# A change to a kernel

A Trainium2 kernel in raw Bass. Each change is traced through the code before it is run; then its result is given, and at the end why.

## The inputs

The reference program's inputs, by name, type and shape:

~~~text
L0_attn_x: float32 [4, 2048, 256]
L0_attn_weight_qkv: float32 [256, 768]
L0_attn_out_w: float32 [256, 256]
L0_attn_out_b: float32 [256]
L0_ffn_W_r: float32 [256, 256]
L0_ffn_W_k: float32 [256, 256]
L0_ffn_W_v: float32 [256, 256]
L0_ffn_mu_r: float32 [256]
L0_ffn_mu_k: float32 [256]
~~~

## The kernel

This version passes the check below. Parts that the changes do not touch are left out, as marked.

~~~python
from contextlib import ExitStack
import concourse.bass as bass
from concourse import mybir
F32 = mybir.dt.float32
F32R = mybir.dt.float32r
F16 = mybir.dt.float16
ALU = mybir.AluOpType
ACT = mybir.ActivationFunctionType
AX = mybir.AxisListType
P = 128
BLK = 512
EPS = 1e-5
LN2 = 0.6931471805599453
def sandwich(nc, x, w_qkv, out_w, out_b, w_r, w_k, w_v, mu_r, mu_k, out):
    NB, N, D = x.shape
    LOW = D // 4
    HALVES = D // P
# ... lines 18 to 21 left out
    RT = 2
    ROWS = RT * P
    UNITS = RT * NC
    PER = N // ROWS
    H = NB * PER
# ... lines 27 to 34 left out
    MIX_EXP = 11
# ... lines 36 to 47 left out
    Y_HIGH = 31
    Y_LOW = 31
    PROJECT = 33
    ATTEND = 33
    ATT_RSQRT = 34
    ATT_NORM = 34
    RESIDUAL = 35
# ... lines 55 to 80 stand in the diff
    FOLD_AT, WEIGHTS_AT, VAL_AT, PEAKS_AT, PEAKS_TURN_AT, DIAGONAL_AT, SPREAD_AT, TOPS_AT = 3, 5, 6, 8, 11, 12, 15, 16
    W_HIGH_AT, W_LOW_AT = (17, 19), (18, 20)
    SLOTS = UNITS * (H - 1) + STORE + 1
    DRAIN = H - 1
    xb = x.rearrange("b (j t p) d -> b j p t d", p=P, t=NT)
    xh = x.rearrange("b (j t p) d -> (b j) p t d", p=P, t=RT)
    oh = out.rearrange("b (j t p) d -> (b j) p t d", p=P, t=RT)
    ctx = ExitStack()
    with ctx:
        def sb(name, shape, dt=F32):
            return ctx.enter_context(nc.sbuf_tensor(name, shape, dt))
        def sem(name):
            return ctx.enter_context(nc.semaphore(name))
# ... lines 94 to 98 left out
        wt_hi = sb("wt_hi", [P, 4, HALVES, D], F16)
        wt_lo = sb("wt_lo", [P, 4, HALVES, D], F16)
        qk_hi = sb("qk_hi", [P, HALVES, D], F16)
        qk_lo = sb("qk_lo", [P, HALVES, D], F16)
        bias_row = sb("bias_row", [P, D])
        mu = sb("mu", [P, 2, HALVES])
        minus_half = sb("minus_half", [P, NT])
        eps = sb("eps", [P, RT])
        zeros = sb("zeros", [P, RT])
        MU, ROW_0, ROW_1 = 4, 5, 6
        PEAKS = 7
# ... lines 110 to 112 left out
        top = sb("top", [P, PEAKS])
        inv_top = sb("inv_top", [P, PEAKS])
        weight_scale_of = sb("weight_scale_of", [P, 4])
        row_square = sb("row_square", [P, 1])
        inv_row = sb("inv_row", [P, 1])
        inv_row_mix = sb("inv_row_mix", [P, 1])
        key_part = sb("key_part", [P, 1])
# ... lines 120 to 126 stand in the diff
        w_sum = sb("w_sum", [P, 1])
        w_inv = sb("w_inv", [P, 1])
        w_scale = sb("w_scale", [P, 1])
        kappa = sb("kappa", [P, 1])
        minus_kappa = sb("minus_kappa", [P, 1])
        xs = sb("xs", [P, 2, NT, D])
        planes = sb("planes", [P, 2, NKT, 3, P], F16)
        turned = sb("turned", [P, 2, NKT, 3, P], F16)
# ... lines 135 to 138 left out
        q_hi = sb("q_hi", [P, 2, HALVES, ROWS], F16)
        q_lo = sb("q_lo", [P, 2, HALVES, ROWS], F16)
        probs = sb("probs", [P, 2, RT, N])
        p_hi = sb("p_hi", [P, 2, N], F16)
        p_lo = sb("p_lo", [P, 2, N], F16)
        pt_hi = sb("pt_hi", [P, 2, NKT, ROWS], F16)
        pt_lo = sb("pt_lo", [P, 2, NKT, ROWS], F16)
# ... lines 146 to 151 left out
        y_hi = sb("y_hi", [P, HALVES, ROWS], F16)
        y_lo = sb("y_lo", [P, HALVES, ROWS], F16)
        x_res = sb("x_res", [P, 2, RT, D])
        att = sb("att", [P, 2, RT, D])
# ... lines 156 to 163 left out
        rst = sb("rst", [P, RT, 6])
        rmv = sb("rmv", [P, RT, 2])
        rvar = sb("rvar", [P, RT])
        rrstd = sb("rrstd", [P, RT])
        gst = sb("gst", [P, RT, 6])
        gmv = sb("gmv", [P, RT, 2])
        gvar = sb("gvar", [P, RT])
# ... lines 171 to 176 stand in the diff
        xm_hi = sb("xm_hi", [P, 2, HALVES, ROWS], F16)
        xm_lo = sb("xm_lo", [P, 2, HALVES, ROWS], F16)
        rec = sb("rec", [P, RT, D])
        relu = sb("relu", [P, HALVES, ROWS])
        square = sb("square", [P, HALVES, ROWS])
        sq_hi = sb("sq_hi", [P, HALVES, ROWS], F16)
        sq_lo = sb("sq_lo", [P, HALVES, ROWS], F16)
# ... lines 184 to 186 left out
        QUERY_BANK = TURN_BANK = M[0]
# ... lines 188 to 191 left out
        def pair(ap):
            return ap.rearrange("p (t d) -> p t d", t=2)
        def folded(tile):
            return tile[:, :, :] if tile is relu else pair(tile[:, :])
        def unit(h, u):
            return (u % RT, u // RT) if h == 0 else divmod(u, NC)
        def at(k, offset):
            h, rest = divmod(k - offset, UNITS)
            return h if rest == 0 and 0 <= h < H else None
        def begun(k, offset):
            return min(max((k - offset) // UNITS + 1, 0), H)
# ... lines 203 to 218 left out
        ident_zero = sem("ident_zero"); ident_made = sem("ident_made"); consts_made = sem("consts_made")
        w_half_made = sem("w_half_made"); w_rounded = sem("w_rounded"); w_turned = sem("w_turned")
        w_copied = sem("w_copied"); qk_multiplied = sem("qk_multiplied"); out_multiplied = sem("out_multiplied")
        peak_made = sem("peak_made"); peak_summed = sem("peak_summed"); sum_kept = sem("sum_kept")
        w_inv_made = sem("w_inv_made"); w_scale_made = sem("w_scale_made"); kappa_made = sem("kappa_made")
        qk_hi_made = sem("qk_hi_made"); qk_lo_made = sem("qk_lo_made")
        val_kept = sem("val_kept"); row_norms = sem("row_norms"); peaks_made = sem("peaks_made")
# ... lines 226 to 232 stand in the diff
        pre_stats = sem("pre_stats"); pre_moments = sem("pre_moments"); pre_eps = sem("pre_eps")
        pre_rstd = sem("pre_rstd"); pre_normed = sem("pre_normed")
        plane_hi_made = sem("plane_hi_made"); plane_lo_made = sem("plane_lo_made")
        xt_in = [sem(f"xt_in{i}") for i in range(NC)]
        q_done = sem("q_done"); q_hi_made = sem("q_hi_made"); q_lo_made = sem("q_lo_made")
        s_done = sem("s_done"); s_copied = sem("s_copied"); max_made = sem("max_made"); bias_made = sem("bias_made")
        exp_made = sem("exp_made"); p_hi_made = sem("p_hi_made"); p_lo_made = sem("p_lo_made")
        pt_in = [sem(f"pt_in{i}") for i in range(RT)]
        pv_done = sem("pv_done"); y_hi_made = sem("y_hi_made"); y_lo_made = sem("y_lo_made")
        inv_made = sem("inv_made"); o_done = sem("o_done"); att_made = sem("att_made")
        res_in = [sem(f"res_in{i}") for i in range(2)]
        stored = [sem(f"stored{i}") for i in range(2)]
        a_stats = sem("a_stats"); a_moments = sem("a_moments"); a_eps_added = sem("a_eps_added")
        a_mean_turned = sem("a_mean_turned"); a_rstd_made = sem("a_rstd_made"); a_shift_made = sem("a_shift_made")
# ... lines 247 to 252 stand in the diff
        key_done = sem("key_done"); relu_made = sem("relu_made"); sq_made = sem("sq_made"); sq_hi_made = sem("sq_hi_made")
        sq_lo_made = sem("sq_lo_made")
        rec_done = sem("rec_done"); rec_made = sem("rec_made")
        val_done = sem("val_done"); gated_made = sem("gated_made")
        g_stats = sem("g_stats"); g_moments = sem("g_moments"); g_eps_added = sem("g_eps_added")
        g_mean_turned = sem("g_mean_turned"); g_rstd_made = sem("g_rstd_made"); g_shift_made = sem("g_shift_made")
# ... lines 259 to 262 left out
        stage_w = f32(pt_lo[:, 1].rearrange("p k q -> p (k q)")).rearrange("p (w h c) -> p w h c", w=4, h=HALVES)
        w_half = rec.rearrange("p t d -> p (t d)").bitcast(F16)[:, 0:3 * D]
        turned_w = res.rearrange("p i t c -> p (i t c)").rearrange("p (w h c) -> p w h c", w=4, h=HALVES)
# ... lines 266 to 269 left out
        first = [xs[:, 0], xs[:, 1], gate.rearrange("p i t d -> p (i t) d"), att.rearrange("p i t d -> p (i t) d")]
# ... lines 271 to 275 left out
        def _(sp):
            def load_x(n):
                b, i = divmod(n, NJ)
                to, done = rows_of(n), x_in[n % NJ]
                sp.dma_start(to[:, :, 0:LOW], xb[b, i, :, :, D - LOW:D]).then_inc(done, 16)
                sp.dma_start(to[:, :, LOW:2 * LOW], xb[b, i, :, :, 0:LOW]).then_inc(done, 16)
                sp.dma_start(to[:, :, 2 * LOW:D], xb[b, i, :, :, LOW:D - LOW]).then_inc(done, 16)
            def reload_x(n):
                sp.wait_ge(plane_lo_made, NJ if n < NJ + 2 else n - 1)
                load_x(n)
            def load_qkv(cols, done):
                sp.dma_start(stage_qkv[0][0:LOW, cols], w_qkv[D - LOW:D, cols]).then_inc(done, 16)
                sp.dma_start(stage_qkv[0][LOW:P, cols], w_qkv[0:LOW, cols]).then_inc(done, 16)
                sp.dma_start(stage_qkv[1][:, cols], w_qkv[LOW:D - LOW, cols]).then_inc(done, 16)
            def turn_planes(n):
                b, i = divmod(n, NJ)
                kts = slice(i * NT, (i + 1) * NT)
                if b >= 2 and i == 0:
                    sp.wait_ge(s_done, (b - 1) * PER * UNITS)
                sp.wait_ge(plane_lo_made, n + 1)
                sp.dma_start_transpose(turned[:, b % 2, kts].rearrange("p k l t -> p (k l) t"),
                                       planes[:, b % 2, kts].rearrange("p k l d -> p (k l d)")).then_inc(xt_in[i], 16)
            def turn_probs(h, t):
                a, cols = h % 2, slice(t * P, (t + 1) * P)
                if h == 1 and t == 0:
                    sp.wait_ge(w_turned, 7)
                if h >= 2 and t == 0:
                    sp.wait_ge(pv_done, h - 1)
                sp.wait_ge(p_hi_made, h * RT + t + 1)
# ... lines 305 to 310 stand in the diff
                sp.dma_start(x_res[:, h % 2], xh[h]).then_inc(res_in[h % 2], 16)
            def store(h):
                sp.wait_ge(out_made, (h + 1) * RT)
                sp.dma_start(oh[h], gate[:, h % 2]).then_inc(stored[h % 2], 16)
            def load_weight(i):
                sp.dma_start(stage_w[:, i], STAGED[i].rearrange("(h p) c -> p h c", p=P)).then_inc(vo_in if i == 0 else w_in, 16)
# ... lines 317 to 324 left out
            load_weight(2)
            load_weight(3)
            turn_planes(2)
            turn_planes(3)
            sp.dma_start(bias_row[:, :], out_b.rearrange("(a n) -> a n", a=1).broadcast_to([P, D])).then_inc(vec_in, 16)
            for i, m in enumerate((mu_r, mu_k)):
# ... lines 331 to 336 stand in the diff
                if (n := prep(k, PREP_TURN)) is not None:
                    turn_planes(n)
                if (n := prep(k, PREP_LOAD)) is not None:
                    reload_x(n)
                if (h := at(k, STORE)) is not None:
                    store(h)
                if (h := at(k, LOAD_RES)) is not None:
                    load_residual(h)
            for i in range(2):
                sp.wait_ge(stored[i], H // 2 * 16)
        @block.gpsimd
        def _(pool):
            pool.memset(ident[:, :], 0.0).then_inc(ident_zero, 1)
            pool.memset(minus_half[:, :], -0.5).then_inc(consts_made, 1)
            pool.memset(eps[:, :], EPS).then_inc(consts_made, 1)
# ... lines 352 to 356 left out
            pool.memset(xt[:, 0, :, 0:1], 0.0).then_inc(carried, 1)
            pool.wait_ge(consts_made, 3)
            def pre_rsqrt(n):
                i = n % 2
                pool.wait_ge(pre_moments, (n + 1) * NT)
                pool.tensor_scalar(pvar[:, i, :], pmv[:, i, :, 1], EPS, 2.0 ** (-2 * X_EXP), ALU.add,
                                   ALU.mult).then_inc(pre_eps, 1)
                pool.wait_ge(pre_eps, n + 1)
                pool.tensor_tensor(prstd[:, i, :], pvar[:, i, :], minus_half[:, :], ALU.pow).then_inc(pre_rstd, 1)
            def scales():
                pool.wait_ge(top_made, 1)
                pool.tensor_tensor(row_square[:, :], top[:, ROW_0:ROW_0 + 1], top[:, ROW_1:ROW_1 + 1],
                                   ALU.add).then_inc(row_square_made, 1)
# ... lines 370 to 377 stand in the diff
                pool.tensor_tensor(inv_row_mix[:, :], inv_row[:, :], inv_top[:, MU:MU + 1], ALU.mult).then_inc(parts_made, 1)
                pool.wait_ge(parts_made, 3)
                pool.tensor_scalar(rec_scale[:, :], rec_part[:, :], 2.0 ** (-1 - MIX_EXP - W_EXP), 0.0, ALU.mult,
                                   ALU.add).then_inc(scales_made, 1)
                pool.tensor_scalar(key_scale[:, :], key_part[:, :], 2.0 ** (3 - MIX_EXP - W_EXP), 0.0, ALU.mult,
                                   ALU.add).then_inc(scales_made, 1)
                pool.tensor_tensor(feed_scale[:, 0:1], inv_row_mix[:, :], inv_row_mix[:, :], ALU.mult).then_inc(feed_part_made, 1)
                pool.wait_ge(feed_part_made, 1)
                pool.tensor_tensor(feed_scale[:, 1:2], feed_scale[:, 0:1], inv_top[:, VAL:VAL + 1],
                                   ALU.mult).then_inc(feed_part_made, 1)
                pool.wait_ge(feed_part_made, 2)
                pool.tensor_tensor(feed_scale[:, 0:1], feed_scale[:, 1:2], feed_scale[:, 1:2], ALU.mult).then_inc(feed_part_made, 1)
                pool.wait_ge(feed_part_made, 3)
                for t in range(RT):
                    pool.tensor_scalar(gate_eps[:, t:t + 1], feed_scale[:, 0:1], EPS * 2.0 ** (2 * (7 + W_EXP)), 0.0, ALU.mult,
                                       ALU.add).then_inc(scales_made, 1)
            def att_rsqrt(h):
                pool.wait_ge(a_moments, (h + 1) * RT)
                pool.tensor_tensor(avar[:, :], amv[:, :, 1], eps[:, :], ALU.add).then_inc(a_eps_added, 1)
                if h < DRAIN:
                    pool.tensor_tensor(aminus[:, :], zeros[:, :], amv[:, :, 0], ALU.subtract).then_inc(a_mean_turned, 1)
                pool.wait_ge(a_eps_added, h + 1)
                pool.tensor_tensor(arstd[:, :], avar[:, :], minus_half[:, 0:RT], ALU.pow).then_inc(a_rstd_made, 1)
                if h < DRAIN:
                    pool.wait_ge(a_rstd_made, h + 1)
                    pool.wait_ge(a_mean_turned, h + 1)
# ... lines 404 to 410 stand in the diff
                pool.wait_ge(g_moments, (h + 1) * RT)
                if h == 0:
                    pool.wait_ge(scales_made, 3 + RT)
                pool.tensor_tensor(gvar[:, :], gmv[:, :, 1], gate_eps[:, :], ALU.add).then_inc(g_eps_added, 1)
                if h < DRAIN:
                    pool.tensor_tensor(gminus[:, :], zeros[:, :], gmv[:, :, 0], ALU.subtract).then_inc(g_mean_turned, 1)
                pool.wait_ge(g_eps_added, h + 1)
                pool.tensor_tensor(grstd[:, :], gvar[:, :], minus_half[:, 0:RT], ALU.pow).then_inc(g_rstd_made, 1)
                if h < DRAIN:
                    pool.wait_ge(g_rstd_made, h + 1)
                    pool.wait_ge(g_mean_turned, h + 1)
                    pool.tensor_tensor(gshift[:, :], gminus[:, :], grstd[:, :], ALU.mult).then_inc(g_shift_made, 1)
            def add_attention(h):
                pool.wait_ge(res_in[h % 2], (h // 2 + 1) * 16)
                if h >= 4:
                    pool.wait_ge(out_made, (h - 3) * RT)
                for t in range(RT):
# ... lines 428 to 433 stand in the diff
                pool.tensor_tensor(diff[:, :, :], xt[:, h % 2, :, 1:ROWS + 1], xt[:, h % 2, :, 0:ROWS],
                                   ALU.subtract).then_inc(diff_made, 1)
            def carry(h):
                if h + 1 == H:
                    return
                if h >= 1:
                    pool.wait_ge(mixed_made, h * 4)
                if (h + 1) % PER == 0:
# ... lines 442 to 451 stand in the diff
                pool.tensor_tensor(sq_lo[:, :, :], square[:, :, :], sq_hi[:, :, :], ALU.subtract).then_inc(sq_lo_made, 1)
            def finish(h):
                for t in range(RT):
                    pool.wait_ge(g_normed, h * RT + t + 1)
                    pool.tensor_tensor(gate[:, h % 2, t, :], gate[:, h % 2, t, :], res[:, h % 4, t, :],
                                       ALU.add).then_inc(out_made, 1)
            def planes_low(n):
                pool.wait_ge(plane_hi_made, n + 1)
                pool.tensor_tensor(planes[:, 0, n * NT:(n + 1) * NT, 2, :], rows_of(n)[:, :, P:D],
                                   planes[:, 0, n * NT:(n + 1) * NT, 1, :], ALU.subtract).then_inc(plane_lo_made, 1)
# ... lines 462 to 468 left out
            for k in range(SLOTS):
                if k == TOPS_AT + 1:
                    scales()
                if (h := at(k, SQUARE_LOW)) is not None and h < DRAIN:
                    squares_low(h)
                if (h := at(k, GATE_RSQRT)) is not None:
                    gate_rsqrt(h)
                if (h := at(k, ATT_RSQRT)) is not None:
                    att_rsqrt(h)
                if (h := at(k, RES_RSQRT)) is not None:
# ... lines 479 to 490 stand in the diff
                    finish(h)
        @block.scalar
        def _(act):
            def copy(out_, in_, scale=1.0):
                return act.activation(out_, in_, ACT.Copy, scale=scale)
            def round_weights(i, cols, loaded, loads):
                act.wait_ge(loaded, loads * 16)
                copy(w_half[:, cols], stage_qkv[0][:, cols]).then_inc(w_half_made, 1)
                act.wait_ge(w_half_made, i + 1)
                copy(stage_qkv[0][:, cols], w_half[:, cols]).then_inc(w_rounded, 1)
            def weight_turned(i, scale=1.0):
                act.wait_ge(w_turned, i + 1)
                copy(turned_w[:, i], pair(TURN_BANKS[i][:, :]), scale).then_inc(w_copied, 1)
            def row_norms_of():
                act.wait_ge(w_in, (len(STAGED) - 1) * 16)
                for e in range(HALVES):
                    act.activation(square[:, e, :], stage_w[:, KEY, e], ACT.Square,
                                   accum_out=peaks[:, ROW_0 + e:ROW_0 + e + 1]).then_inc(row_norms, 1)
            def keep_val():
                act.wait_ge(w_turned, 7)
                copy(relu[:, :, :], pair(TURN_BANKS[6][:, :])).then_inc(val_kept, 1)
            def weight_high(i):
                w, from_ = WEIGHTS[i]
                act.wait_ge(weight_scale_made, 1)
                act.activation(wt_hi[:, w], folded(from_), ACT.Identity,
                               scale=weight_scale_of[:, w:w + 1]).then_inc(w_hi_made, 1)
            def qk_high():
                act.wait_ge(w_scale_made, 1)
                act.activation(qk_hi[:, :, :], pair(QK_BANK[:, :]), ACT.Identity, scale=w_scale[:, 0:1]).then_inc(qk_hi_made, 1)
            def planes_high(n):
# ... lines 521 to 524 left out
                copy(planes[:, b % 2, i * NT:(i + 1) * NT, 0:2, :],
                     rows_of(n).rearrange("p t (l d) -> p t l d", l=2)).then_inc(plane_hi_made, 1)
            def query_high(h):
# ... lines 528 to 530 left out
                copy(q_hi[:, h % 2], pair(QUERY_BANK[:, :]), 2.0 ** -Q_EXP).then_inc(q_hi_made, 1)
            def exponents(h, t):
# ... lines 533 to 535 left out
                act.activation(probs[:, h % 2, t, :], probs[:, h % 2, t, :], ACT.Exp, bias=exp_bias[:, t:t + 1],
                               scale=kappa[:, 0:1], accum_out=row_sum[:, h % 4, t:t + 1]).then_inc(exp_made, 1)
            def probs_high(h, t):
# ... lines 539 to 541 left out
                copy(p_hi[:, t, :], probs[:, h % 2, t, :]).then_inc(p_hi_made, 1)
            def attended_high(h):
                act.wait_ge(pv_done, h + 1)
                if h >= 1:
                    act.wait_ge(o_done, h)
                copy(y_hi[:, :, :], pair(Y[h % 2][:, :]), 2.0 ** -(P_EXP + X_EXP)).then_inc(y_hi_made, 1)
            def attention_norm(h):
                act.wait_ge(a_shift_made, h + 1)
# ... lines 550 to 570 stand in the diff
                    act.wait_ge(gated_made, h)
                act.activation(rec[:, :, :], pair(REC_BANK[:, :]), ACT.Tanh,
                               scale=rec_scale[:, 0:1]).then_inc(rec_made, 1)
            def squares(h):
                act.wait_ge(key_done, h + 1)
                act.activation(relu[:, :, :], pair(KEY_BANK[:, :]), ACT.Relu).then_inc(relu_made, 1)
# ... lines 577 to 579 left out
                act.activation(square[:, :, :], relu[:, :, :], ACT.Square, scale=key_scale[:, 0:1]).then_inc(sq_made, 1)
                act.activation(sq_hi[:, :, :], relu[:, :, :], ACT.Square, scale=key_scale[:, 0:1]).then_inc(sq_hi_made, 1)
            def gate_norm(h):
                act.wait_ge(g_shift_made, h + 1)
                for t in range(RT):
                    act.activation(gate[:, h % 2, t, :], gate[:, h % 2, t, :], ACT.Identity, bias=gshift[:, t:t + 1],
                                   scale=grstd[:, t:t + 1]).then_inc(g_normed, 1)
# ... lines 587 to 597 left out
            planes_high(3)
            for k in range(SLOTS):
                if (h := at(k, Y_HIGH)) is not None:
                    attended_high(h)
                if (ht := exp_at(k, FIRST_EXP, EXP)) is not None:
                    exponents(*ht)
                if (ht := exp_at(k, FIRST_HIGH, HIGH)) is not None:
# ... lines 605 to 618 stand in the diff
                    gate_norm(h)
                if (n := prep(k, PREP_HIGH)) is not None:
                    planes_high(n)
                if k == VAL_AT:
                    row_norms_of()
                    keep_val()
                for i in range(2):
# ... lines 626 to 629 left out
        def _(dve):
# ... lines 631 to 641 left out
            def pre_norm(n):
                i = n % 2
                dve.wait_ge(pre_rstd, n + 1)
                for t in range(NT):
                    o = rows_of(n)[:, t, :]
                    dve.tensor_scalar(o, o, pmv[:, i, t, 0:1], prstd[:, i, t:t + 1],
                                      ALU.subtract, ALU.mult).then_inc(pre_normed, 1)
            def planes_low(n):
# ... lines 650 to 652 left out
                dve.tensor_tensor(planes[:, b % 2, kts, 2, :], rows_of(n)[:, :, P:D], planes[:, b % 2, kts, 1, :],
                                  ALU.subtract).then_inc(plane_lo_made, 1)
# ... lines 655 to 657 left out
            def weight_factors():
# ... lines 659 to 662 left out
                dve.tensor_scalar(kappa[:, :], w_sum[:, :], SCALE * 2.0 ** -22, None, ALU.mult).then_inc(kappa_made, 1)
                dve.tensor_scalar(minus_kappa[:, :], w_sum[:, :], -SCALE * 2.0 ** -22, None, ALU.mult).then_inc(kappa_made, 1)
                dve.wait_ge(w_inv_made, 1)
                dve.tensor_scalar(w_scale[:, :], w_inv[:, :], 2.0 ** A_EXP, None, ALU.mult).then_inc(w_scale_made, 1)
            def qk_low():
                dve.wait_ge(qk_hi_made, 1)
                dve.scalar_tensor_tensor(out=qk_lo[:, :, :], in0=pair(QK_BANK[:, :]), scalar=w_scale[:, 0:1],
                                         in1=qk_hi[:, :, :], op0=ALU.mult, op1=ALU.subtract).then_inc(qk_lo_made, 1)
            def weight_low(i):
                w, from_ = WEIGHTS[i]
                dve.wait_ge(w_hi_made, i + 1)
                dve.scalar_tensor_tensor(out=wt_lo[:, w], in0=folded(from_), scalar=weight_scale_of[:, w:w + 1],
                                         in1=wt_hi[:, w], op0=ALU.mult, op1=ALU.subtract).then_inc(w_lo_made, 1)
            def peaks_of():
                dve.wait_ge(w_in, (len(STAGED) - 1) * 16)
                dve.wait_ge(vec_in, (1 + 2 * HALVES) * 16)
                dve.tensor_reduce(peaks[:, KEY:VAL + 1], stage_w[:, KEY:VAL + 1].rearrange("p w h c -> p w (h c)"), AX.X,
                                  ALU.max, apply_absolute_value=True).then_inc(peaks_made, 1)
                dve.tensor_reduce(peaks[:, MU:MU + 1], mu.rearrange("p i h -> p (i h)"), AX.X, ALU.max,
# ... lines 682 to 685 left out
            def diagonal_of_peaks():
# ... lines 687 to 689 left out
                dve.tensor_scalar(peak_diag[:, :], ident[0:PEAKS, 0:PEAKS], peak_of[:, 0:1], None, ALU.mult).then_inc(diag_made, 1)
            def tops():
                dve.wait_ge(peaks_spread, 1)
                dve.tensor_scalar(top[:, :], PEAKS_BANK[:, 0:PEAKS], LEAST, None, ALU.max).then_inc(mix_top_made, 1)
                dve.wait_ge(mix_top_made, 1)
                dve.tensor_scalar(top[:, MU:MU + 1], top[:, MU:MU + 1], 1.0, None, ALU.add).then_inc(top_made, 1)
                dve.wait_ge(top_made, 1)
                dve.reciprocal(inv_top[:, :], top[:, :]).then_inc(inv_top_made, 1)
                dve.wait_ge(inv_top_made, 1)
                dve.tensor_scalar(weight_scale_of[:, :], inv_top[:, OUT:VAL + 1], 2.0 ** W_EXP, None,
                                  ALU.mult).then_inc(weight_scale_made, 1)
            def query_low(h):
                dve.wait_ge(q_hi_made, h + 1)
                dve.scalar_tensor_tensor(out=q_lo[:, h % 2], in0=pair(QUERY_BANK[:, :]), scalar=2.0 ** -Q_EXP,
                                         in1=q_hi[:, h % 2], op0=ALU.mult, op1=ALU.subtract).then_inc(q_lo_made, 1)
            def score_out(k):
# ... lines 706 to 710 left out
                dve.tensor_scalar(probs[:, h % 2, t, c * BLK:(c + 1) * BLK], S[k % RING][:, :], 1.0, None, ALU.mult, ALU.max,
# ... lines 712 to 714 left out
            def row_bias(h, t, k):
                n = h * RT + t + 1
                dve.wait_ge(s_copied, k + 1)
                dve.tensor_scalar(max_copy[:, t, :], chunk_max[:, t, :], 1.0, None, ALU.mult, ALU.max,
                                  accum_out=row_max[:, t:t + 1]).then_inc(max_made, 1)
                dve.wait_ge(max_made, n)
                dve.tensor_scalar(exp_bias[:, t:t + 1], row_max[:, t:t + 1], minus_kappa[:, 0:1], P_EXP * LN2,
                                  ALU.mult, ALU.add).then_inc(bias_made, 1)
            def probs_low(h, t):
                dve.wait_ge(p_hi_made, h * RT + t + 1)
                dve.tensor_tensor(p_lo[:, t, :], probs[:, h % 2, t, :], p_hi[:, t, :], ALU.subtract).then_inc(p_lo_made, 1)
            def attended_low(h):
                dve.wait_ge(y_hi_made, h + 1)
                dve.scalar_tensor_tensor(out=y_lo[:, :, :], in0=pair(Y[h % 2][:, :]), scalar=2.0 ** -(P_EXP + X_EXP),
                                         in1=y_hi[:, :, :], op0=ALU.mult, op1=ALU.subtract).then_inc(y_lo_made, 1)
            def inverse_sums(h):
# ... lines 731 to 733 left out
                dve.tensor_scalar(inv_sum[:, h % 4, :], inv_sum[:, h % 4, :], top[:, OUT:OUT + 1], None,
                                  ALU.mult).then_inc(inv_made, 1)
            def attention(h):
                dve.wait_ge(inv_made, h + 1)
                dve.wait_ge(o_done, h + 1)
                for t in range(RT):
                    dve.scalar_tensor_tensor(out=att[:, h % 2, t, :], in0=OUT_BANK[:, t * D:(t + 1) * D],
                                             scalar=inv_sum[:, h % 4, t:t + 1], in1=bias_row[:, :],
                                             op0=ALU.mult, op1=ALU.add).then_inc(att_made, 1)
            def attention_stats(h):
                for t in range(RT):
                    dve.wait_ge(att_made, h * RT + t + 1)
                    dve.bn_stats(ast[:, t, :], att[:, h % 2, t, :]).then_inc(a_stats, 1)
# ... lines 747 to 750 left out
            def residual_stats(h):
# ... lines 752 to 756 left out
                for t in range(RT):
                    dve.bn_aggr(rmv[:, t, :], rst[:, t, :]).then_inc(r_moments, 1)
            def mix_in(h):
                dve.wait_ge(r_rstd_made, h + 1)
                for t in range(RT):
                    dve.tensor_scalar(att[:, h % 2, t, :], res[:, h % 4, t, :], rmv[:, t, 0:1], rrstd[:, t:t + 1],
                                      ALU.subtract, ALU.mult).then_inc(mix_in_made, 1)
            def mix(h, i):
                dve.wait_ge(diff_made, h + 1)
                if h >= 1:
                    dve.wait_ge(xm_lo_made, h * 2)
                for e in range(HALVES):
                    dve.scalar_tensor_tensor(out=mixed[:, i, e, :], in0=diff[:, e, :], scalar=mu[:, i, e:e + 1],
                                             in1=xt[:, h % 2, e, 0:ROWS], op0=ALU.mult, op1=ALU.add).then_inc(mixed_made, 1)
            def gated(h):
# ... lines 772 to 775 left out
                dve.scalar_tensor_tensor(out=gate[:, h % 2], in0=rec[:, :, :], scalar=1.0, in1=pair(FEED_BANK[:, :]),
                                         op0=ALU.add, op1=ALU.mult).then_inc(gated_made, 1)
# ... lines 778 to 785 left out
            def add_attention(h):
                dve.wait_ge(res_in[h % 2], (h // 2 + 1) * 16)
                if h >= 4:
                    dve.wait_ge(out_made, (h - 3) * RT)
                for t in range(RT):
                    dve.wait_ge(att_normed, h * RT + t + 1)
                    dve.tensor_tensor(res[:, h % 4, t, :], x_res[:, h % 2, t, :], att[:, h % 2, t, :],
                                       ALU.add).then_inc(res_made, 1)
# ... lines 794 to 805 stand in the diff
                dve.tensor_tensor(sq_lo[:, :, :], square[:, :, :], sq_hi[:, :, :], ALU.subtract).then_inc(sq_lo_made, 1)
            def finish(h):
                for t in range(RT):
                    dve.wait_ge(g_normed, h * RT + t + 1)
                    dve.tensor_tensor(gate[:, h % 2, t, :], gate[:, h % 2, t, :], res[:, h % 4, t, :],
                                       ALU.add).then_inc(out_made, 1)
            def attention_norm(h):
                dve.wait_ge(a_rstd_made, h + 1)
                for t in range(RT):
                    o = att[:, h % 2, t, :]
                    dve.tensor_scalar(o, o, amv[:, t, 0:1], arstd[:, t:t + 1], ALU.subtract, ALU.mult).then_inc(att_normed, 1)
            def gate_norm(h):
                dve.wait_ge(g_rstd_made, h + 1)
                for t in range(RT):
                    o = gate[:, h % 2, t, :]
                    dve.tensor_scalar(o, o, gmv[:, t, 0:1], grstd[:, t:t + 1], ALU.subtract, ALU.mult).then_inc(g_normed, 1)
# ... lines 822 to 839 left out
            for k in range(SLOTS):
                if k < H * UNITS:
# ... lines 842 to 844 left out
                if (ht := exp_at(k, FIRST_LOWER, LOWER)) is not None:
                    probs_low(*ht)
                if (h := at(k, ATTEND)) is not None:
                    attention(h)
                    attention_stats(h)
                if (h := at(k, ATT_NORM)) is not None and h >= DRAIN:
# ... lines 851 to 860 stand in the diff
                    gated(h)
                if (h := at(k, GATE_STATS)) is not None:
                    gated_stats(h)
                if (h := at(k, GATE_NORM)) is not None and h >= DRAIN:
                    gate_norm(h)
                if (h := at(k, FINISH)) is not None and h >= DRAIN:
# ... lines 867 to 869 left out
                for i in range(2):
                    if (h := at(k, MIX[i])) is not None:
                        mix(h, i)
                if (h := at(k, MIX_IN)) is not None:
                    mix_in(h)
# ... lines 875 to 896 left out
        def _(pe):
# ... lines 898 to 901 left out
            def queries(h):
# ... lines 903 to 906 left out
                for m in range(HALVES):
                    cols = slice(m * P, (m + 1) * P)
                    to = pair(QUERY_BANK[:, :])[:, m, :]
# ... lines 910 to 915 left out
            def scores(k):
# ... lines 917 to 919 left out
                if u == 0:
                    pe.wait_ge(q_lo_made, h + 1)
# ... lines 922 to 933 left out
            def attend(h, kt):
# ... lines 935 to 944 left out
                to = pair(Y[h % 2][:, :])
# ... lines 946 to 955 left out
            def by_rows(to, a_hi, a_lo, w, done):
                for t in range(RT):
                    rows = slice(t * P, (t + 1) * P)
                    for e in range(HALVES):
                        mm = three(to[:, t * D:(t + 1) * D], a_hi[:, e, rows], a_lo[:, e, rows],
                                   wt_hi[:, w, e, :], wt_lo[:, w, e, :], e == 0, e == HALVES - 1)
                mm.then_inc(done, 1)
            def project_out(h, k):
                pe.wait_ge(y_lo_made, h + 1)
                if h == 0:
                    pe.wait_ge(w_lo_made, len(WEIGHTS))
                if h >= 1:
                    pe.wait_ge(att_made, h * RT)
# ... lines 969 to 977 stand in the diff
                                          att[:, h % 2, t, e * P:(e + 1) * P], ident[:, :])
                mm.then_inc(mix_in_turned, 1)
            def receptance(h):
                pe.wait_ge(xm_lo_made, h * 2 + 1)
                if h >= 1:
                    pe.wait_ge(gated_made, h)
                by_rows(REC_BANK, xm_hi[:, 0], xm_lo[:, 0], REC, rec_done)
            def mix_keys(h, k):
                pe.wait_ge(xm_lo_made, h * 2 + 2)
                pe.wait_ge(att_made, RT * begun(k, PROJECT))
                for m in range(HALVES):
                    cols = slice(m * P, (m + 1) * P)
                    for e in range(HALVES):
                        mm = three(pair(KEY_BANK[:, :])[:, m, :], wt_hi[:, KEY, e, cols], wt_lo[:, KEY, e, cols],
                                   xm_hi[:, 1, e, :], xm_lo[:, 1, e, :], e == 0, e == HALVES - 1)
# ... lines 993 to 997 left out
            sources = [[stage_qkv[e][:, w * D:(w + 1) * D] for e in range(HALVES)] for w in range(3)]
            sources += [[stage_w[:, w, e] for e in range(HALVES)] for w in range(4)]
            def turn_weight(i):
                for h in range(HALVES):
                    for e in range(HALVES):
# ... lines 1003 to 1005 left out
            def multiply_weights(a, b, to, done):
                pe.wait_ge(w_copied, b + 1)
                for e in range(HALVES):
                    for h in range(HALVES):
                        mm = pe.matmul(to[:, e * D:(e + 1) * D], turned_w[:, a, h, e * P:(e + 1) * P],
                                       turned_w[:, b, h, :], start=h == 0, stop=h == HALVES - 1)
# ... lines 1012 to 1023 left out
            queries(0)
            for k in range(SLOTS):
                if k < H * UNITS:
                    scores(k)
                for v in range(UNITS):
                    if (h := at(k, VALUES + v)) is not None:
                        for kt in range(STEPS * v, STEPS * (v + 1)):
# ... lines 1031 to 1038 stand in the diff
                    mix_keys(h, k)
                if (h := at(k, FEED)) is not None:
# ... lines 1041 to 1048 stand in the diff
                if k == WEIGHTS_AT:
                    pe.wait_ge(w_in, (len(STAGED) - 1) * 16)
                    for i in range(4, 7):
                        turn_weight(i)
                if k == PEAKS_TURN_AT:
                    pe.wait_ge(peaks_made, 3)
                    pe.wait_ge(row_norms, HALVES)
# ... lines 1056 to 1078 left out
~~~

## The check

Each version is built for the chip and then run in the instruction-level simulator with its race detector on. The run must end, and the outputs must be finite and agree with the reference within bounds. A version can fail by a data race, a semaphore race, a deadlock, NaN or inf, wrong values, a read of memory that it has not written, or a refusal by the build. The simulator fills memory that was never written with NaN and refuses most reads of bytes that still belong to an earlier tile.

## Change 1, to the kernel above

~~~diff
--- before.py
+++ after.py
@@ -55,26 +55,29 @@
     RES_STATS = 36
     RES_RSQRT = 39
     MIX_IN = 39
+    MIX_HIGH = 40
+    MIX_LOW = 41
+    TURN_MIX = 42
     TURN = 41
     XT = 41
-    DIFF = 41
-    MIX = (44, 45)
-    SPLIT = 47
-    SPLIT_LOW = 47
-    RECEPT = 50
-    KEYS = 50
-    RECEPT_OUT = 53
-    SQUARE = 52
-    SQUARE_LOW = 52
-    FEED = 55
-    GATE = 55
-    GATE_STATS = 56
-    GATE_RSQRT = 56
-    GATE_NORM = 57
-    FINISH = 58
-    STORE = 63
+    DIFF = 45
+    MIX = (48, 50)
+    SPLIT = (49, 51)
+    SPLIT_LOW = (50, 52)
+    RECEPT = 53
+    KEYS = 54
+    RECEPT_OUT = 54
+    SQUARE = 55
+    SQUARE_LOW = 56
+    FEED = 58
+    GATE = 60
+    GATE_STATS = 61
+    GATE_RSQRT = 62
+    GATE_NORM = 62
+    FINISH = 63
+    STORE = 65
     QUERY = -6
-    Q_HIGH = -6
+    Q_HIGH = -5
     Q_LOW = -3
     PREP, PREP_EVERY = 18, 12
     PREP_LOAD, PREP_STATS, PREP_RSQRT, PREP_NORM, PREP_HIGH, PREP_LOWER, PREP_TURN = -8, 0, 1, 2, 4, 6, 7
@@ -120,7 +123,7 @@
         key_scale = sb("key_scale", [P, 1])
         rec_part = sb("rec_part", [P, 1])
         rec_scale = sb("rec_scale", [P, 1])
-        mix_scale = sb("mix_scale", [P, 1])
+        mix_shrink = sb("mix_shrink", [P, 2])
         feed_scale = sb("feed_scale", [P, 2])
         gate_eps = sb("gate_eps", [P, RT])
         w_peak = sb("w_peak", [P, 1])
@@ -171,6 +174,8 @@
         gminus = sb("gminus", [P, RT])
         grstd = sb("grstd", [P, RT])
         gshift = sb("gshift", [P, RT])
+        mx = sb("mx", [P, 2, RT, HALVES, P], F16)
+        mxt = sb("mxt", [P, 2, RT, HALVES, P], F16)
         xt = sb("xt", [P, 2, HALVES, ROWS + 1])
         diff = sb("diff", [P, HALVES, ROWS])
         mixed = sb("mixed", [P, 2, HALVES, ROWS])
@@ -226,7 +231,7 @@
         peaks_turned = sem("peaks_turned"); peak_kept = sem("peak_kept"); diag_made = sem("diag_made")
         peaks_spread = sem("peaks_spread"); top_made = sem("top_made"); mix_top_made = sem("mix_top_made")
         inv_top_made = sem("inv_top_made"); weight_scale_made = sem("weight_scale_made")
-        row_square_made = sem("row_square_made"); inv_row_made = sem("inv_row_made"); parts_made = sem("parts_made")
+        row_square_made = sem("row_square_made"); inv_row_made = sem("inv_row_made"); mix_part_made = sem("mix_part_made"); parts_made = sem("parts_made")
         scales_made = sem("scales_made"); feed_part_made = sem("feed_part_made"); sum_inverted = sem("sum_inverted")
         w_hi_made = sem("w_hi_made"); w_lo_made = sem("w_lo_made")
         x_in = [sem(f"x_in{i}") for i in range(NJ)]
@@ -247,6 +252,7 @@
         att_normed = sem("att_normed"); res_made = sem("res_made")
         r_stats = sem("r_stats"); r_moments = sem("r_moments"); r_eps_added = sem("r_eps_added")
         r_rstd_made = sem("r_rstd_made"); mix_in_made = sem("mix_in_made")
+        mix_hi_made = sem("mix_hi_made"); mix_lo_made = sem("mix_lo_made"); mix_in = sem("mix_in")
         mix_in_turned = sem("mix_in_turned"); xt_made = sem("xt_made"); carried = sem("carried")
         diff_made = sem("diff_made"); mixed_made = sem("mixed_made"); xm_hi_made = sem("xm_hi_made")
         xm_lo_made = sem("xm_lo_made")
@@ -305,6 +311,13 @@
                 sp.dma_start_transpose(pt_hi[:, a, :, cols], p_hi[:, t, :]).then_inc(pt_in[t], 16)
                 sp.wait_ge(p_lo_made, h * RT + t + 1)
                 sp.dma_start_transpose(pt_lo[:, a, :, cols], p_lo[:, t, :]).then_inc(pt_in[t], 16)
+            def turn_mix(h):
+                if h >= 1:
+                    sp.wait_ge(xt_made, h)
+                sp.wait_ge(mix_hi_made, h + 1)
+                sp.wait_ge(mix_lo_made, h + 1)
+                sp.dma_start_transpose(mxt.rearrange("p l t e r -> p (l t e) r"),
+                                       mx.rearrange("p l t e d -> p (l t e d)")).then_inc(mix_in, 16)
             def load_residual(h):
                 if h >= 2:
                     sp.wait_ge(res_made, (h - 1) * RT)
@@ -331,6 +344,8 @@
                 for h in range(HALVES):
                     sp.dma_start(mu[:, i, h:h + 1], m[h * P:(h + 1) * P].rearrange("(p a) -> p a", a=1)).then_inc(vec_in, 16)
             for k in range(SLOTS):
+                if (h := at(k, TURN_MIX)) is not None and h < DRAIN:
+                    turn_mix(h)
                 for t in range(RT):
                     if (h := at(k, TURN_P[t])) is not None:
                         turn_probs(h, t)
@@ -370,8 +385,10 @@
                 pool.wait_ge(row_square_made, 1)
                 pool.tensor_tensor(inv_row[:, :], row_square[:, :], minus_half[:, 0:1], ALU.pow).then_inc(inv_row_made, 1)
                 pool.wait_ge(inv_top_made, 1)
-                pool.tensor_scalar(mix_scale[:, :], inv_top[:, MU:MU + 1], 2.0 ** MIX_EXP, 0.0, ALU.mult,
-                                   ALU.add).then_inc(scales_made, 1)
+                pool.tensor_scalar(mix_shrink[:, 0:1], top[:, MU:MU + 1], 2.0 ** -MIX_EXP, 0.0, ALU.mult,
+                                   ALU.add).then_inc(mix_part_made, 1)
+                pool.wait_ge(mix_part_made, 1)
+                pool.tensor_tensor(mix_shrink[:, 1:2], mix_shrink[:, 0:1], mix_shrink[:, 0:1], ALU.mult).then_inc(scales_made, 1)
                 pool.tensor_tensor(rec_part[:, :], top[:, REC:REC + 1], top[:, MU:MU + 1], ALU.mult).then_inc(parts_made, 1)
                 pool.wait_ge(inv_row_made, 1)
                 pool.tensor_tensor(key_part[:, :], top[:, KEY:KEY + 1], inv_row[:, :], ALU.mult).then_inc(parts_made, 1)
@@ -404,7 +421,9 @@
                     pool.tensor_tensor(ashift[:, :], aminus[:, :], arstd[:, :], ALU.mult).then_inc(a_shift_made, 1)
             def res_rsqrt(h):
                 pool.wait_ge(r_moments, (h + 1) * RT)
-                pool.tensor_tensor(rvar[:, :], rmv[:, :, 1], eps[:, :], ALU.add).then_inc(r_eps_added, 1)
+                if h == 0:
+                    pool.wait_ge(scales_made, 3 + RT)
+                pool.tensor_scalar(rvar[:, :], rmv[:, :, 1], EPS, mix_shrink[:, 1:2], ALU.add, ALU.mult).then_inc(r_eps_added, 1)
                 pool.wait_ge(r_eps_added, h + 1)
                 pool.tensor_tensor(rrstd[:, :], rvar[:, :], minus_half[:, 0:RT], ALU.pow).then_inc(r_rstd_made, 1)
             def gate_rsqrt(h):
@@ -428,6 +447,19 @@
                     pool.wait_ge(att_normed, h * RT + t + 1)
                     pool.tensor_tensor(res[:, h % 4, t, :], x_res[:, h % 2, t, :], att[:, h % 2, t, :],
                                        ALU.add).then_inc(res_made, 1)
+            def mix_low(h):
+                if h >= 1:
+                    pool.wait_ge(mix_in, 16 * h)
+                pool.wait_ge(mix_hi_made, h + 1)
+                pool.tensor_tensor(mx[:, 1], att[:, h % 2].rearrange("p t (e d) -> p t e d", e=HALVES), mx[:, 0],
+                                   ALU.subtract).then_inc(mix_lo_made, 1)
+            def mix_in_sum(h):
+                pool.wait_ge(mix_in, 16 * (h + 1))
+                if h >= 2:
+                    pool.wait_ge(mixed_made, (h - 1) * 4)
+                    pool.wait_ge(carried, h)
+                pool.tensor_tensor(xt[:, h % 2, :, 1:ROWS + 1].rearrange("p e (t r) -> p t e r", t=RT), mxt[:, 0], mxt[:, 1],
+                                   ALU.add).then_inc(xt_made, 1)
             def differences(h):
                 pool.wait_ge(xt_made, h + 1)
                 pool.wait_ge(carried, h + 1)
@@ -442,10 +474,9 @@
                     pool.memset(xt[:, (h + 1) % 2, :, 0:1], 0.0).then_inc(carried, 1)
                 else:
                     pool.tensor_copy(xt[:, (h + 1) % 2, :, 0:1], xt[:, h % 2, :, ROWS:ROWS + 1]).then_inc(carried, 1)
-            def split_low(h):
-                for i in range(2):
-                    pool.wait_ge(xm_hi_made, h * 2 + i + 1)
-                    pool.tensor_tensor(xm_lo[:, i], mixed[:, i], xm_hi[:, i], ALU.subtract).then_inc(xm_lo_made, 1)
+            def split_low(h, i):
+                pool.wait_ge(xm_hi_made, h * 2 + i + 1)
+                pool.tensor_tensor(xm_lo[:, i], mixed[:, i], xm_hi[:, i], ALU.subtract).then_inc(xm_lo_made, 1)
             def squares_low(h):
                 pool.wait_ge(sq_made, h + 1)
                 pool.wait_ge(sq_hi_made, h + 1)
@@ -479,12 +510,16 @@
                     res_rsqrt(h)
                 if (h := at(k, RESIDUAL)) is not None and h < DRAIN:
                     add_attention(h)
+                if (h := at(k, MIX_LOW)) is not None and h < DRAIN:
+                    mix_low(h)
                 if (h := at(k, DIFF)) is not None:
                     if h < DRAIN:
+                        mix_in_sum(h)
                         differences(h)
                     carry(h)
-                if (h := at(k, SPLIT_LOW)) is not None and h < DRAIN:
-                    split_low(h)
+                for i in range(2):
+                    if (h := at(k, SPLIT_LOW[i])) is not None and h < DRAIN:
+                        split_low(h, i)
                 if (n := prep(k, PREP_RSQRT)) is not None:
                     pre_rsqrt(n)
                 if (h := at(k, FINISH)) is not None and h < DRAIN:
@@ -550,21 +585,21 @@
                 for t in range(RT):
                     act.activation(att[:, h % 2, t, :], att[:, h % 2, t, :], ACT.Identity, bias=ashift[:, t:t + 1],
                                    scale=arstd[:, t:t + 1]).then_inc(att_normed, 1)
+            def mix_high(h):
+                act.wait_ge(mix_in_made, (h + 1) * RT)
+                if h >= 1:
+                    act.wait_ge(mix_in, 16 * h)
+                copy(mx[:, 0], att[:, h % 2].rearrange("p t (e d) -> p t e d", e=HALVES)).then_inc(mix_hi_made, 1)
             def mix_in_out(h):
-                act.wait_ge(mix_in_turned, h + 1)
-                if h >= 2:
-                    act.wait_ge(mixed_made, (h - 1) * 4)
-                    act.wait_ge(carried, h)
-                if h == 0:
-                    act.wait_ge(scales_made, 3 + RT)
-                act.activation(xt[:, h % 2, :, 1:ROWS + 1], pair(TURN_BANK[:, :]), ACT.Identity,
-                               scale=mix_scale[:, 0:1]).then_inc(xt_made, 1)
-            def split_high(h):
+                act.wait_ge(mix_in_turned, 1)
+                act.wait_ge(mixed_made, (h - 1) * 4)
+                act.wait_ge(carried, h)
+                copy(xt[:, h % 2, :, 1:ROWS + 1], pair(TURN_BANK[:, :])).then_inc(xt_made, 1)
+            def split_high(h, i):
                 if h >= 1:
                     act.wait_ge(key_done, h)
-                for i in range(2):
-                    act.wait_ge(mixed_made, h * 4 + 2 * i + 2)
-                    copy(xm_hi[:, i], mixed[:, i]).then_inc(xm_hi_made, 1)
+                act.wait_ge(mixed_made, h * 4 + 2 * i + 2)
+                copy(xm_hi[:, i], mixed[:, i]).then_inc(xm_hi_made, 1)
             def receptance(h):
                 act.wait_ge(rec_done, h + 1)
                 if h >= 1:
@@ -605,14 +640,17 @@
                     probs_high(*ht)
                 if (h := at(k, ATT_NORM)) is not None and h < DRAIN:
                     attention_norm(h)
-                if (h := at(k, XT)) is not None:
+                if (h := at(k, MIX_HIGH)) is not None and h < DRAIN:
+                    mix_high(h)
+                if (h := at(k, XT)) is not None and h >= DRAIN:
                     mix_in_out(h)
                 if (h := at(k, RECEPT_OUT)) is not None:
                     receptance(h)
                 if (h := at(k, SQUARE)) is not None:
                     squares(h)
-                if (h := at(k, SPLIT)) is not None:
-                    split_high(h)
+                for i in range(2):
+                    if (h := at(k, SPLIT[i])) is not None:
+                        split_high(h, i)
                 if (h := at(k, Q_HIGH)) is not None and h >= 1:
                     query_high(h)
                 if (h := at(k, GATE_NORM)) is not None and h < DRAIN:
@@ -794,12 +832,12 @@
             def differences(h):
                 dve.wait_ge(xt_made, h + 1)
                 dve.wait_ge(carried, h + 1)
+                dve.wait_ge(mixed_made, h * 4)
                 dve.tensor_tensor(diff[:, :, :], xt[:, h % 2, :, 1:ROWS + 1], xt[:, h % 2, :, 0:ROWS],
                                    ALU.subtract).then_inc(diff_made, 1)
-            def split_low(h):
-                for i in range(2):
-                    dve.wait_ge(xm_hi_made, h * 2 + i + 1)
-                    dve.tensor_tensor(xm_lo[:, i], mixed[:, i], xm_hi[:, i], ALU.subtract).then_inc(xm_lo_made, 1)
+            def split_low(h, i):
+                dve.wait_ge(xm_hi_made, h * 2 + i + 1)
+                dve.tensor_tensor(xm_lo[:, i], mixed[:, i], xm_hi[:, i], ALU.subtract).then_inc(xm_lo_made, 1)
             def squares_low(h):
                 dve.wait_ge(sq_made, h + 1)
                 dve.wait_ge(sq_hi_made, h + 1)
@@ -851,10 +889,11 @@
                     attention_norm(h)
                 if (h := at(k, RESIDUAL)) is not None and h >= DRAIN:
                     add_attention(h)
-                if (h := at(k, DIFF)) is not None and h >= DRAIN:
+                if (h := at(k, XT)) is not None and h >= DRAIN:
                     differences(h)
-                if (h := at(k, SPLIT_LOW)) is not None and h >= DRAIN:
-                    split_low(h)
+                for i in range(2):
+                    if (h := at(k, SPLIT_LOW[i])) is not None and h >= DRAIN:
+                        split_low(h, i)
                 if (h := at(k, SQUARE_LOW)) is not None and h >= DRAIN:
                     squares_low(h)
                 if (h := at(k, GATE)) is not None:
@@ -969,9 +1008,9 @@
                 if (keys_before := begun(k, KEYS)) > 0:
                     pe.wait_ge(relu_made, keys_before)
                 by_rows(OUT_BANK, y_hi, y_lo, OUT, o_done)
-            def turn_mix_in(h, k):
+            def turn_mix_in(h):
                 pe.wait_ge(mix_in_made, (h + 1) * RT)
-                pe.wait_ge(q_lo_made, begun(k, QUERY))
+                pe.wait_ge(q_lo_made, H)
                 for e in range(HALVES):
                     for t in range(RT):
                         mm = pe.transpose(TURN_BANK[:, e * ROWS + t * P:e * ROWS + (t + 1) * P],
@@ -1031,8 +1070,8 @@
                             attend(h, kt)
                 if (h := at(k, PROJECT)) is not None:
                     project_out(h, k)
-                if (h := at(k, TURN)) is not None:
-                    turn_mix_in(h, k)
+                if (h := at(k, TURN)) is not None and h >= DRAIN:
+                    turn_mix_in(h)
                 if (h := at(k, RECEPT)) is not None:
                     receptance(h)
                 if (h := at(k, KEYS)) is not None:
@@ -1041,8 +1080,6 @@
                     feed(h)
                 if (h := at(k, QUERY)) is not None and h >= 1:
                     pe.wait_ge(q_lo_made, h)
-                    if (turned_before := begun(k, TURN)) > 0:
-                        pe.wait_ge(xt_made, turned_before)
                     queries(h)
                 if k == FOLD_AT:
                     multiply_weights(2, 3, FOLD_BANK, out_multiplied)
~~~

### Trace

1. Hunks in order.
 - Offsets: `MIX_HIGH/MIX_LOW/TURN_MIX = 40/41/42` are new. `DIFF` goes 41→45, `MIX` (44,45)→(48,50), `SPLIT` and `SPLIT_LOW` become pairs, and all later stages and `Q_HIGH` move. `TURN` and `XT` stay 41.
 - `mix_scale` becomes `mix_shrink` [P,2]. Buffers `mx`, `mxt` and semaphores `mix_part_made`, `mix_hi_made`, `mix_lo_made`, `mix_in` are new.
 - SP: `turn_mix` (DMA transpose mx→mxt), h < DRAIN.
 - Pool: `scales`, `res_rsqrt`, new `mix_low` and `mix_in_sum`, `split_low` per i.
 - ACT: `mix_high` for h < DRAIN; `mix_in_out` only for h = DRAIN; `split_high` per i.
 - DVE: `differences` gains a `mixed_made` wait and is called at `XT`; `split_low` per i.
 - PE: `turn_mix_in` only for DRAIN, and `queries` loses its `xt_made` wait.

2. Sizes. `planes_low` slices `P:D` against a P-wide plane, so D=256 and HALVES=2. `stage_w` views `pt_lo[:, 1]` (NKT·ROWS F16) as 4·HALVES·D fp32: NKT·256·2 = 4·2·256·4 bytes, so NKT=16 and N=2048 at 128 rows per tile. `score_out` writes BLK=512 columns per chunk c of N, so NC=4 and UNITS=RT·NC=8. The definition of NC is left out, but `unit`'s `divmod(u, NC)` and the four `first` blocks agree. Stage h at offset o runs at k = 8h+o. Growth of mx and mxt is 2·2·2·2·128·2 = 4 KiB per partition; the total cannot be formed.

3. Scales. Does the count 3+RT still hold? `scales_made` gets mix_shrink 1, rec 1, key 1, gate_eps 2: total 5 = 3+RT. `mix_shrink[:,1]` is written before the last of these and `res_rsqrt(0)` waits for 5. `(var+EPS)·(top·2^-11)^2` to the power -0.5 is rstd·2^11/top, the old scale moved forward. `top` is guarded by `wait_ge(top_made, 1)`. `mix_part_made` orders the square behind its factor. Closed.

4. The transpose path, h < DRAIN. `mix_in(h)` (DVE, 39) fills `att[h%2]`; `mix_high` waits `mix_in_made, (h+1)*RT`, `mix_low` waits `mix_hi_made, h+1`, `turn_mix` waits both. Reuse of mx waits `mix_in, 16*h`, the full completion of the earlier DMA, which the Trainium skill's DMA page requires. Because `mix_hi(h)` must pass that wait, only one DMA on `mix_in` is in flight, so 16·(h+1) is unambiguous. Reuse of mxt waits `xt_made, h`. The transposes all issue from SP, hence a single transposing stream in the printed lines. Layout: block (l,t,e) of 128 columns lands as `mxt[d,l,t,e,r]`, which `mix_in_sum` reads as p t e r against the rearranged xt. All SBUF operands, legal for Pool.

5. Does `attention(h+2)` overwrite `att[h%2]` while mix_high or mix_low reads it? It runs on DVE at 8h+49. DVE's `mix(h,0)` at 8h+48 waited `diff_made, h+1`, and Pool issues that after `mix_in_sum(h)` has waited for the DMA, which itself waited for mix_hi and mix_lo. Closed by `dve.wait_ge(diff_made, h + 1)`.

6. Does Pool's `differences(h)` overwrite the single `diff` under `mix(h-1)`? It has no `mixed_made` wait of its own. Its waits on `carried` reach only mix(h-2). Pool at 8h+44 runs `split_low(h-1,1)`, waiting `xm_hi_made, 2h`; ACT raised that after `mixed_made` reached 4(h-1)+4 = 4h. Pool's `differences(h)` is at 8h+45, behind that wait. Closed for h < DRAIN.

7. xt reuse. `mix_in_sum(h)` waits `mixed_made, (h-1)*4` and `carried, h`, covering mix(h-2) and carry(h-2). Two engines increment `xt_made`: Pool through DRAIN-1, then ACT. Pool's `differences(DRAIN-1)` waits `xt_made, DRAIN` at 8·DRAIN+37, before `res_rsqrt(DRAIN)` at 8·DRAIN+39, on which ACT's increment depends. Ordered.

8. PE banks. `queries` no longer waits on `xt_made`, but TURN_BANK is used only in the drain, after `q_lo_made, H`, and ACT's query read precedes q_lo. `mix_keys(h)` at 8h+54 waits on attention through h+2, which runs at 8h+49. `project_out(h)` at 8h+33 waits on relu through h-3, at 8h+31. Both are earlier slots.

9. Split reuse. `split_high(h,i)` waits `key_done, h`; PE runs receptance at 53 and keys at 54, and the skill's TensorE page has matmuls complete in program order, so both xm planes are free. `mix(h,·)` waits `xm_lo_made, h*2`, freeing `mixed`.

10. The DVE drain. With h = DRAIN, `if (h := at(k, XT)) is not None and h >= DRAIN: differences(h)` runs at k = 8·DRAIN+41. It issues `dve.wait_ge(mixed_made, h * 4)`, that is 4·DRAIN. Who raises it? `mix(h, i)`, on DVE, twice per call (e in HALVES) and twice per h, called by `at(k, MIX[i])`.
 - mix(DRAIN-1, 0): k = 8·DRAIN-8+48 = 8·DRAIN+40. Count after it: 4(DRAIN-1)+2 = 4·DRAIN-2.
 - mix(DRAIN-1, 1): k = 8·DRAIN-8+50 = 8·DRAIN+42.
 The wait thus stands on the DVE queue one slot before the two increments it needs. For example, at DRAIN=15 the wait is for 60 at slot 161; mix(14,0) at 160 brings 58; mix(14,1) is at 162 on the same queue.

11. Can another engine supply the missing two? No other printed `then_inc(mixed_made, …)` exists, and `split_high`'s `h*4 + 2*i + 2` matches exactly four increments per h. Could the call be moved for the drain? `at` has no drain case, and the printed `MIX` loop takes every h. The same-slot order of XT and MIX does not matter, since the slots differ. The old offsets had mix(h-1,1) at 8h+37, ahead of 41; moving MIX to 50 and keeping XT at 41 inverted this.

12. Weighing. Steps 3 to 9 give no earlier certain fault. Step 10 is independent of schedule: DVE is strict FIFO in the skill's PSUM page, and its sequencer waits on a value only its own later instructions produce. Everything behind it (ACT, PE, the final stores) starves. The forecast is a hang in the last pass.

Verdict before the run: it deadlocks (chance of passing: 4 in 100).

### Result

The version deadlocked.

~~~text
DeadlockException: Deadlock detected!
simulate(): machine quiescent with 35 timeline(s) still parked — deadlock:
  core 0 I-13007: parked on SemWait { wait: SyncWait { sync_type: semaphore, id: 209, ant_name: Some("gated_made"), wait_mode: sem_ge_imm, wait_value: Some(30), wait_reg: None }, receive_overhead_ns: 29 }
  core 0 I-2296: parked on SemWait { wait: SyncWait { sync_type: semaphore, id: 199, ant_name: Some("xm_hi_made"), wait_mode: sem_ge_imm, wait_value: Some(62), wait_reg: None }, receive_overhead_ns: 35 }
~~~

## Trying a fix

Steps 10 and 11 found it: DVE stands in `differences(31)` on `mixed_made` 124. Hence ACT never raises `xm_hi_made` to Pool's 62 (`split_low(30, 1)`), and `gated(29)` never gives 30. The call must follow `mix(30, 1)`; `DIFF` does, keeping the needed wait.

~~~diff
--- before.py
+++ after.py
@@ -890,5 +890,5 @@
                 if (h := at(k, RESIDUAL)) is not None and h >= DRAIN:
                     add_attention(h)
-                if (h := at(k, XT)) is not None and h >= DRAIN:
+                if (h := at(k, DIFF)) is not None and h >= DRAIN:
                     differences(h)
                 for i in range(2):
~~~

With H=32, `differences(31)` moves from slot 289 to 293, after `mix(30, 1)` at 290 and before `mix(31, 0)` at 296. Its other inputs, ACT's `xt_made` at 289 and `carried` from Pool at 285, come earlier. No space or count changes. The first run stopped before most of the last drain, so a race there, a left-out bank wait or wrong values could still show; the printed handovers of `xm_lo_made`, `g_normed` and `out_made` look ordered. Chance of passing: 87 in 100.

The patched version passed the check.

The run confirms that the patch removes the deadlock, and no second fault showed. It says nothing of a chip, where the patched version was not run. The patch cures the fault: the wait on `mixed_made` stays, and only the last pass's `differences` moves. It gives up the place of that subtraction at `XT`, ahead of `mix(30, 1)`. Slot 291 would also come behind the mix.

## Why change 1 failed

The rule comes from the code and from the Trainium skill, which makes the VectorE queue strict FIFO: a wait must not stand ahead of the only instructions that raise it.

In the original kernel, `MIX = (44, 45)` put `mix(30, 1)` at 285, ahead of `DIFF` at 289, and there was no such wait.

A chip would hang too (not run), since its DVE also waits on its own later work.

The trace in hindsight. The forecast was right by the right cause. The two printed waits stand downstream of it; DVE's own wait on `mixed_made` is not among the printed lines and follows from the code, and the patch that moves only that call passes. Step 10 decided it, and step 11 confirmed that no other printed line increments `mixed_made`; both hold.

The DRAIN of 15 was only an example. UNITS = 8 rested on an inference, since the definition of NC is left out; the parked values fit it. The patched version has the added transpose path and differs only in the DVE call, so the simulator accepts what steps 4 to 9 found safe; it settles nothing about a chip.

To carry over. When pipeline offsets are moved or a wait is added on an in-order queue, compute the slot of the wait and of its last needed increment on that same queue, for the drain pass separately.
